# Raw-engine GRU, top-2 routing and SwiGLU experts in one software pipeline over eight 32-step chunks

A Trainium2 kernel in raw Bass, reviewed for correctness before it was run.

## The reference

~~~python
import numpy as np
import jax
import jax.numpy as jnp
def _softmax(x, axis=-1):
    return jax.nn.softmax(x, axis=axis)
def _gelu(x):
    return jax.nn.gelu(x, approximate=True)
def _silu(x):
    return jax.nn.silu(x)
def _sigmoid(x):
    return jax.nn.sigmoid(x)
def _layernorm(x, axis=-1, eps=1e-05):
    m = jnp.mean(x, axis=axis, keepdims=True)
    v = jnp.var(x, axis=axis, keepdims=True)
    return (x - m) / jnp.sqrt(v + eps)
def _scatter_add(tgt, idx, src, axis=0):
    return tgt.at[idx].add(src)
def _segment_sum(src, seg, n):
    return jax.ops.segment_sum(src, seg, n)
kernel_name = 'mk_adaln_ffn_d1_seqx_r4_936328'
def setup_inputs(seed: int=0):
    np.random.seed(seed)
    _w = jnp.asarray
    def _rec_inputs():
        import jax
        import jax.numpy as jnp
        _rk = jax.random.key(seed)
        x = -1.394e-06 + 0.9999 * jax.random.normal(jax.random.fold_in(_rk, 1), (16, 256, 512), jnp.float32)
        _lenS = 256 - jax.random.randint(jax.random.fold_in(_rk, 7), (16,), 0, max(1, 256 // 4) + 1, jnp.int32)
        _lenS2 = 256 - jax.random.randint(jax.random.fold_in(_rk, 8), (16,), 0, max(1, 256 // 4) + 1, jnp.int32)
        cond_2048 = -0.00499425 + 1.0058 * jax.random.normal(jax.random.fold_in(_rk, 11), (16, 512), jnp.float32)
        return (x, cond_2048)
    x, cond_2048 = _rec_inputs()
    def _L0_cond_setup():
        import jax, jax.numpy as jnp
        import numpy as np
        B, T, D = (16, 128, 512)
        key = jax.random.key(seed)
        k0, k1, k2, k3 = jax.random.split(key, 4)
        scale = 1.0 / np.sqrt(D)
        return {'initial_state': jax.random.normal(k0, (B, D), jnp.float32), 'inputs': jax.random.normal(k1, (B, T, D), jnp.float32), 'W_ih': jax.random.normal(k2, (D, 3 * D), jnp.float32) * scale, 'W_hh': jax.random.normal(k3, (D, 3 * D), jnp.float32) * scale, 'b_ih': jnp.zeros((3 * D,), jnp.float32), 'b_hh': jnp.zeros((3 * D,), jnp.float32)}
    _L0_cond_all = _L0_cond_setup()
    _L0_cond_in = {k: v for k, v in _L0_cond_all.items() if k in ('W_ih', 'W_hh', 'b_ih', 'b_hh')}
    del _L0_cond_all
    def _L0_ffn_setup():
        import jax, jax.numpy as jnp
        import numpy as np
        TOP_K = 2
        key = jax.random.key(seed)
        ks = jax.random.split(key, 5)
        B, T, D, E, H = (4, 512, 512, 8, 352)
        s = 1.0 / np.sqrt(D)
        sh = 1.0 / np.sqrt(H)
        return {'x': jax.random.normal(ks[0], (B, T, D), dtype=jnp.float32), 'Wg': jax.random.normal(ks[1], (E, D), dtype=jnp.float32) * s, 'W1': jax.random.normal(ks[2], (E, H, D), dtype=jnp.float32) * s, 'W2': jax.random.normal(ks[3], (E, H, D), dtype=jnp.float32) * s, 'W3': jax.random.normal(ks[4], (E, D, H), dtype=jnp.float32) * sh}
    _L0_ffn_all = _L0_ffn_setup()
    _L0_ffn_in = {k: v for k, v in _L0_ffn_all.items() if k in ('Wg', 'W1', 'W2', 'W3')}
    del _L0_ffn_all
    return {'x': x, 'cond_2048': cond_2048, 'L0_cond_W_ih': _L0_cond_in['W_ih'], 'L0_cond_W_hh': _L0_cond_in['W_hh'], 'L0_cond_b_ih': _L0_cond_in['b_ih'], 'L0_cond_b_hh': _L0_cond_in['b_hh'], 'L0_ffn_Wg': _L0_ffn_in['Wg'], 'L0_ffn_W1': _L0_ffn_in['W1'], 'L0_ffn_W2': _L0_ffn_in['W2'], 'L0_ffn_W3': _L0_ffn_in['W3']}
def reference(x, cond_2048, L0_cond_W_ih, L0_cond_W_hh, L0_cond_b_ih, L0_cond_b_hh, L0_ffn_Wg, L0_ffn_W1, L0_ffn_W2, L0_ffn_W3):
    import jax
    import jax.numpy as jnp
    def _L0_cond_ref(initial_state, inputs, W_ih, W_hh, b_ih, b_hh):
        import jax, jax.numpy as jnp
        import numpy as np
        B, T, D = (16, 128, 512)
        def cell(h, x):
            gi = x @ W_ih + b_ih
            gh = h @ W_hh + b_hh
            i_r, i_z, i_n = jnp.split(gi, 3, axis=-1)
            h_r, h_z, h_n = jnp.split(gh, 3, axis=-1)
            r = jax.nn.sigmoid(i_r + h_r)
            z = jax.nn.sigmoid(i_z + h_z)
            n = jnp.tanh(i_n + r * h_n)
            h_new = (1.0 - z) * n + z * h
            return (h_new, h_new)
        xs = jnp.swapaxes(inputs, 0, 1)
        _, hs = jax.lax.scan(cell, initial_state, xs)
        return jnp.swapaxes(hs, 0, 1)
    def _L0_ffn_ref(x, Wg, W1, W2, W3):
        import jax, jax.numpy as jnp
        import numpy as np
        TOP_K = 2
        E = Wg.shape[0]
        scores = jnp.einsum('btd,ed->bte', x, Wg)
        topk_s, topk_i = jax.lax.top_k(scores, TOP_K)
        probs = jax.nn.softmax(topk_s, axis=-1)
        onehot = (topk_i[..., None] == jnp.arange(E)).astype(x.dtype)
        w = jnp.einsum('btk,btke->bte', probs, onehot)
        y = jnp.zeros_like(x)
        for e in range(E):
            h = jax.nn.silu(jnp.einsum('btd,hd->bth', x, W1[e])) * jnp.einsum('btd,hd->bth', x, W2[e])
            y = y + w[..., e:e + 1] * jnp.einsum('bth,dh->btd', h, W3[e])
        return y
    x = x + _L0_ffn_ref(_L0_cond_ref(cond_2048, x, L0_cond_W_ih, L0_cond_W_hh, L0_cond_b_ih, L0_cond_b_hh), L0_ffn_Wg, L0_ffn_W1, L0_ffn_W2, L0_ffn_W3)
    return x
_drawn_inputs = setup_inputs
def setup_inputs(seed=0):
    import zlib
    import numpy as np
    out = dict(_drawn_inputs(seed))
    spreads = {'L0_cond_b_ih': (0.0, 0.1), 'L0_cond_b_hh': (0.0, 0.323)}
    factors = {'cond_2048': 3.616}
    for name, (base, spread) in spreads.items():
        noise = np.random.default_rng([zlib.crc32(name.encode()), seed]).standard_normal(out[name].shape)
        drawn = base * np.exp(spread * noise) if base else spread * noise
        out[name] = jnp.asarray(drawn.astype(out[name].dtype))
    for name, factor in factors.items():
        out[name] = (out[name] * factor).astype(out[name].dtype)
    return out
~~~

## The kernel

A first version; none has passed the check yet.

The kernel runs the 256-step GRU over 16 sequences while the mixture-of-experts FFN of the previous chunk and the input projection of the next chunk fill the tensor engine between recurrent steps. `BLOCKS` fixes which pieces follow each step, and every engine but GpSimd walks the same schedule with hand-written semaphores. Precision is kept by splitting operands into high and low parts: scaled fp16 pairs for the recurrence, and float32r pairs with three products for the projections and experts. Routing weights pass through a DRAM scratch so that they can be broadcast across partitions.

~~~python
from contextlib import ExitStack
import concourse.bass as bass
from concourse import mybir
F32 = mybir.dt.float32
F32R = mybir.dt.float32r
F16 = mybir.dt.float16
I32 = mybir.dt.int32
U32 = mybir.dt.uint32
ALU = mybir.AluOpType
ACT = mybir.ActivationFunctionType
AX_X = mybir.AxisListType.X
AX_XY = mybir.AxisListType.XY
RMAX = bass.bass_isa.ReduceOp.max
P = 128
def gru_moe_kernel(nc, x_feat, x_tok, h0_feat, w_hh, b_feat, w_gate, w_units, w_inproj, out):
    CHUNKS, _, K, TOK = x_feat.shape
    B = h0_feat.shape[2]
    D = K * P
    M = 3 * K
    E = w_gate.shape[2]
    UNITS = w_units.shape[0]
    PER_E = UNITS // E
    GROUPS = w_inproj.shape[0]
    STEPS = TOK // B
    GS = STEPS // GROUPS
    UG = UNITS // GROUPS
    MG = M // GROUPS
    TT = TOK // P
    W1, W2, W3 = 0, K * P, 2 * K * P
    UCOLS = 3 * K * P
    SPLITS = 3
    assert UG % SPLITS == 0 and UG % 2 == 0 and MG * K * P == UCOLS
    BLOCKS = [
        [("A", 0), ("B", 0), ("G", 0)],
        [("A", 1), ("B", 1), ("Y", 0)],
        [("A", 2), ("B", 2)],
        [("Y", 1), ("A", 3), ("B", 3)],
        [("G", 1), ("Y", 2), ("A", 4)],
        [("B", 4), ("Y", 3)],
        [("A", 5), ("B", 5), ("Y", 4)],
        [("G", 2), ("Y", 5)],
    ]
    assert GS == len(BLOCKS)
    (RZ_A, RZ_B, HN_A, HN_B, R_HN, N_PRE, Z_H, ONE_Z, N_MIX, H_NEW, H_HI, H_LO, H_LOG) = range(1, 14)
    GRU_OPS = 13
    (SILU, GATED, WEIGHTED, HID_LO) = range(1, 5)
    FFN_OPS = 4
    with ExitStack() as ctx:
        def sb(name, shape, dt=F32):
            return ctx.enter_context(nc.sbuf_tensor(name, shape, dt))
        def ps(name, shape):
            return ctx.enter_context(nc.psum_tensor(name, shape, F32))
        def sem(name):
            return ctx.enter_context(nc.semaphore(name))
        ident = sb("ident", [P, P])
        iota_e = sb("iota_e", [P, E])
        zeros_r = sb("zeros_r", [P, P], F32R)
        whh = sb("whh", [P, 2, K, M * P], F16)
        bias = sb("bias", [P, 2, M])
        gi_bias = sb("gi_bias", [P, M])
        bhn = sb("bhn", [P, K, B])
        wg_raw = sb("wg_raw", [P, K, E])
        wg = sb("wg", [P, K, P], F32R)
        mags = sb("mags", [P, 8])
        spare = sb("spare", [P, 1])
        sc = sb("sc", [P, 8])
        h_now = sb("h_now", [P, 2, K, B])
        h_parts = sb("h_parts", [P, K, 2, B], F16)
        h_log = sb("h_log", [P, K, TOK])
        rz1 = sb("rz1", [P, 2 * K, B])
        rz = sb("rz", [P, 2 * K, B])
        rzs = sb("rzs", [P, 2 * K, B])
        hn1 = sb("hn1", [P, K, B])
        hn = sb("hn", [P, K, B])
        rh = sb("rh", [P, K, B])
        npre = sb("npre", [P, K, B])
        nt = sb("nt", [P, K, B])
        zh = sb("zh", [P, K, B])
        omz = sb("omz", [P, K, B])
        nmix = sb("nmix", [P, K, B])
        x_raw = sb("x_raw", [P, K, TOK])
        x_split = sb("x_split", [P, 2, K, TOK], F32R)
        wi_split = sb("wi_split", [P, 2, UCOLS], F32R)
        gi = sb("gi", [P, 2, M, TOK])
        assert M * TOK == K * M * P
        whh_raw = gi[:, 1].rearrange("p a b -> p (a b)").rearrange("p (k m) -> p k m", k=K)
        f_split = sb("f_split", [P, 2, K, TOK], F32R)
        w_raw = sb("w_raw", [P, UCOLS])
        wu_split = sb("wu_split", [P, SPLITS, 2, UCOLS], F32R)
        sig = sb("sig", [P, TOK])
        hid = sb("hid", [P, TOK])
        hid_split = sb("hid_split", [P, 2, 2, TOK], F32R)
        scT = sb("scT", [2 * E, TOK])
        score = sb("score", [P, TT, E])
        score1 = sb("score1", [P, TT, E])
        top = sb("top", [P, TT, 8])
        top_i = sb("top_i", [P, TT, 8], U32)
        top_f = sb("top_f", [P, TT, 8])
        gap = sb("gap", [P, TT])
        prob = sb("prob", [P, 2, TT])
        w_1 = sb("w_1", [P, TT, E])
        w_2 = sb("w_2", [P, TT, E])
        w_te = sb("w_te", [P, TT, E])
        wT = sb("wT", [E, TOK])
        w_exp = sb("w_exp", [P, 2, TOK])
        y_sb = sb("y_sb", [P, TT, D])
        w_dram = nc.dram_tensor("w_scratch", [E, TOK], F32, kind="Internal").ap()
        y_ps = ps("y_ps", [P, TT, 512])
        a_ps = ps("a_ps", [P, 512])
        b_ps = ps("b_ps", [P, 512])
        gh_ps = ps("gh_ps", [P, M, 2, B])
        misc_ps = ps("misc_ps", [P, 512])
        loaded = sem("loaded")
        const_ready = sem("const_ready")
        setup = sem("setup")
        mag_ready = sem("mag_ready")
        gh_ready = sem("gh_ready")
        gru_ops = sem("gru_ops")
        sig_rz = sem("sig_rz")
        tanh_n = sem("tanh_n")
        x_loaded = sem("x_loaded")
        x_hi = sem("x_hi")
        x_lo = sem("x_lo")
        wi_loaded = sem("wi_loaded")
        wi_hi = sem("wi_hi")
        wi_lo = sem("wi_lo")
        gi_mm = sem("gi_mm")
        gi_ready = sem("gi_ready")
        wu_loaded = sem("wu_loaded")
        wu_hi = sem("wu_hi")
        wu_lo = sem("wu_lo")
        wu_used = sem("wu_used")
        a_mm = sem("a_mm")
        b_mm = sem("b_mm")
        sig_a = sem("sig_a")
        ffn_ops = sem("ffn_ops")
        hid_hi = sem("hid_hi")
        f_hi = sem("f_hi")
        f_lo = sem("f_lo")
        score_mm = sem("score_mm")
        route_ops = sem("route_ops")
        score_T = sem("score_T")
        probs = sem("probs")
        w_T = sem("w_T")
        wT_out = sem("wT_out")
        w_loaded = [sem("w_even_loaded"), sem("w_odd_loaded")]
        y_read = sem("y_read")
        xres_loaded = sem("xres_loaded")
        stored = sem("stored")
        SC_W, SC_H, SC_INV, SC_IH, SC_NH, SC_PW, SC_PH = range(7)
        def scale(i):
            return sc[:, i:i + 1]
        def walk(eng, start, group, finish):
            with eng.Fori(0, GROUPS) as g:
                group(-1, g, False, True, False)
            start(0, True, False)
            with eng.Fori(0, GROUPS) as g:
                group(0, g, True, True, False)
            with eng.Fori(1, CHUNKS - 1) as c:
                start(c, True, True)
                with eng.Fori(0, GROUPS) as g:
                    group(c, g, True, True, True)
                finish(c)
            start(CHUNKS - 1, False, True)
            with eng.Fori(0, GROUPS) as g:
                group(CHUNKS - 1, g, True, False, True)
            finish(CHUNKS - 1)
            start(CHUNKS, False, True)
            with eng.Fori(0, GROUPS) as g:
                group(CHUNKS, g, False, False, True)
            finish(CHUNKS)
        def step_no(c, g, s):
            return c * STEPS + g * GS + s
        def unit_no(c, g, u):
            return (c - 1) * UNITS + g * UG + u
        def piece_no(c, g, j):
            return (c + 1) * M + g * MG + j
        def group_no(c, g):
            return (c + 1) * GROUPS + g
        N_ROUTE = 6 + 2 * TT + 3 * TT
        N_SETUP = 20 + E
        def settle(eng):
            if eng is nc.sync:
                eng.wait_ge(const_ready, 2)
            else:
                nc.vector.memset(spare[:], 0.0)
        block = ctx.enter_context(nc.Block())
        @block.sync
        def _(sp):
            sp.dma_start(whh_raw[:], w_hh).then_inc(loaded, 16)
            sp.dma_start(h_now[:, 1], h0_feat).then_inc(loaded, 16)
            sp.dma_start(bias[:], b_feat).then_inc(loaded, 16)
            sp.dma_start(wg_raw[:], w_gate).then_inc(loaded, 16)
            def load_x(n):
                settle(nc.sync)
                sp.wait_ge(x_lo, n)
                sp.dma_start(x_raw[:], x_feat[bass.ds(n, 1)].rearrange("o p k t -> (o p) k t")
                             ).then_inc(x_loaded, 16)
            def start(c, proj, ffn):
                if proj:
                    load_x(c + 1)
            def group(c, g, rec, proj, ffn):
                if proj:
                    settle(nc.sync)
                    sp.wait_ge(wi_lo, group_no(c, g))
                    if ffn:
                        settle(nc.sync)
                        sp.wait_ge(wu_lo, unit_no(c, g, 0))
                    sp.dma_start(w_raw[:], w_inproj[bass.ds(g, 1)].rearrange("o p n -> (o p) n")
                                 ).then_inc(wi_loaded, 16)
                if ffn:
                    for u in range(UG):
                        n = unit_no(c, g, u)
                        settle(nc.sync)
                        sp.wait_ge(wu_lo, n)
                        if proj and u == 0:
                            settle(nc.sync)
                            sp.wait_ge(wi_lo, group_no(c, g) + 1)
                        sp.dma_start(w_raw[:],
                                     w_units[bass.ds(g * UG + u, 1)].rearrange("o p n -> (o p) n")
                                     ).then_inc(wu_loaded, 16)
            load_x(0)
            walk(sp, start, group, lambda c: None)
        @block.gpsimd
        def _(pool):
            nc.gpsimd.memset(ident[:], 0.0).then_inc(const_ready, 1)
            pool.wait_ge(const_ready, 1)
            nc.gpsimd.affine_select(out=ident[:], in_=ident[:], compare_op=ALU.not_equal, fill=1.0,
                                    base=0, pattern=[[-1, P]], channel_multiplier=1
                                    ).then_inc(const_ready, 1)
            pool.wait_ge(const_ready, 2)
            pool.wait_ge(setup, 3)
            nc.gpsimd.partition_all_reduce(mags[:, 4:5], mags[:, 2:3], P, RMAX).then_inc(mag_ready, 1)
            nc.gpsimd.partition_all_reduce(mags[:, 5:6], mags[:, 3:4], P, RMAX).then_inc(mag_ready, 1)
            for f in range(CHUNKS):
                if f:
                    pool.wait_ge(stored, 16 * f)
                pool.dma_start(y_sb[:], x_tok[bass.ds(f * TOK, TOK), :].rearrange(
                    "(t p) d -> p t d", p=P)).then_inc(xres_loaded, 16)
                pool.wait_ge(route_ops, N_ROUTE * (f + 1))
                if f:
                    for e in range(2):
                        pool.wait_ge(w_loaded[e], 16 * (E // 2) * f)
                pool.dma_start(w_dram, wT[:]).then_inc(wT_out, 16)
                pool.wait_ge(wT_out, 16 * (f + 1))
                for e in range(E):
                    n = f * UNITS + (e - 1) * PER_E
                    if e == 0:
                        pool.wait_ge(ffn_ops, FFN_OPS * (f * UNITS + 1))
                    if e > 1:
                        pool.wait_ge(ffn_ops, FFN_OPS * (n + 1))
                    pool.dma_start(w_exp[:, e % 2], w_dram[e:e + 1, :].to_broadcast([P, TOK])
                                   ).then_inc(w_loaded[e % 2], 16)
                pool.wait_ge(y_read, TT * (f + 1))
                pool.dma_start(out[bass.ds(f * TOK, TOK), :].rearrange("(t p) d -> p t d", p=P),
                               y_sb[:]).then_inc(stored, 16)
            pool.wait_ge(stored, 16 * CHUNKS)
        @block.scalar
        def _(act):
            def start(c, proj, ffn):
                if proj:
                    split_x(c + 1)
                if ffn:
                    f = c - 1
                    act.wait_ge(gru_ops, GRU_OPS * STEPS * c)
                    act.wait_ge(b_mm, UNITS * f)
                    nc.scalar.copy(f_split[:, 0], h_log[:]).then_inc(f_hi, 1)
                    act.wait_ge(route_ops, (N_ROUTE) * f + N_ROUTE - 3 * TT - 1)
                    nc.scalar.activation(prob[:, 0], gap[:], ACT.Sigmoid).then_inc(probs, 1)
                    nc.scalar.activation(prob[:, 1], gap[:], ACT.Sigmoid, scale=-1.0).then_inc(probs, 1)
            def split_x(n):
                act.wait_ge(x_loaded, 16 * (n + 1))
                act.wait_ge(gi_mm, M * n)
                nc.scalar.copy(x_split[:, 0], x_raw[:]).then_inc(x_hi, 1)
            def split_wi(c, g):
                act.wait_ge(wi_loaded, 16 * (group_no(c, g) + 1))
                act.wait_ge(gi_mm, piece_no(c, g, 0))
                nc.scalar.copy(wi_split[:, 0], w_raw[:]).then_inc(wi_hi, 1)
            def split_wu(c, g, u):
                n = unit_no(c, g, u)
                act.wait_ge(wu_loaded, 16 * (n + 1))
                act.wait_ge(wu_used, n + 1)
                nc.scalar.copy(wu_split[:, u % SPLITS, 0], w_raw[:]).then_inc(wu_hi, 1)
            def group(c, g, rec, proj, ffn):
                if proj:
                    split_wi(c, g)
                if ffn:
                    split_wu(c, g, 0)
                for s in range(GS):
                    if rec:
                        t = step_no(c, g, s)
                        act.wait_ge(gru_ops, GRU_OPS * t + RZ_B)
                        nc.scalar.activation(rzs[:], rz[:], ACT.Sigmoid).then_inc(sig_rz, 1)
                        act.wait_ge(gru_ops, GRU_OPS * t + N_PRE)
                        nc.scalar.activation(nt[:], npre[:], ACT.Tanh).then_inc(tanh_n, 1)
                    for kind, i in BLOCKS[s]:
                        if kind == "G" and proj:
                            n = piece_no(c, g, i)
                            act.wait_ge(gi_mm, n + 1)
                            nc.scalar.activation(gi[:, bass.ds((c + 1) % 2, 1), bass.ds(g * MG + i, 1), :],
                                                 misc_ps[:], ACT.Identity,
                                                 bias=gi_bias[:, bass.ds(g * MG + i, 1)]
                                                 ).then_inc(gi_ready, 1)
                        if kind == "A" and ffn:
                            n = unit_no(c, g, i)
                            act.wait_ge(a_mm, n + 1)
                            nc.scalar.activation(sig[:], a_ps[:], ACT.Sigmoid, scale=scale(SC_IH)
                                                 ).then_inc(sig_a, 1)
                            if i + 1 < UG:
                                split_wu(c, g, i + 1)
                        if kind == "B" and ffn:
                            n = unit_no(c, g, i)
                            act.wait_ge(ffn_ops, FFN_OPS * (n + 1) + WEIGHTED)
                            act.wait_ge(wu_used, n + 2)
                            nc.scalar.copy(hid_split[:, i % 2, 0], hid[:]).then_inc(hid_hi, 1)
            act.wait_ge(setup, N_SETUP)
            split_x(0)
            walk(act, start, group, lambda c: None)
        @block.vector
        def _(dve):
            done = [0]
            def chain(ins):
                done[0] += 1
                ins.then_inc(setup, 1)
                dve.wait_ge(setup, done[0])
            V = nc.vector
            dve.sem_inc(ffn_ops, FFN_OPS)
            dve.wait_ge(loaded, 64)
            chain(V.tensor_reduce(mags[:, 2:3], whh_raw[:], AX_XY, ALU.max, apply_absolute_value=True))
            chain(V.tensor_reduce(mags[:, 3:4], h_now[:, 1], AX_XY, ALU.max, apply_absolute_value=True))
            chain(V.tensor_scalar(mags[:, 3:4], mags[:, 3:4], 1.0, None, ALU.max))
            dve.wait_ge(mag_ready, 2)
            chain(V.tensor_scalar(mags[:, 4:6], mags[:, 4:6], 2.0 ** -40, None, ALU.max))
            chain(V.tensor_scalar(sc[:, SC_PW:SC_PH + 1].bitcast(I32), mags[:, 4:6].bitcast(I32),
                                  0x7F800000, None, ALU.bitwise_and))
            chain(V.tensor_scalar(sc[:, SC_W:SC_H + 1].bitcast(I32), sc[:, SC_PW:SC_PH + 1].bitcast(I32),
                                  -1.0, float((127 + 14 + 127) << 23), ALU.mult, ALU.add))
            chain(V.tensor_scalar(sc[:, SC_IH:SC_IH + 1], scale(SC_PH), 2.0 ** -14, None, ALU.mult))
            chain(V.tensor_scalar(sc[:, SC_INV:SC_INV + 1], scale(SC_PW), 2.0 ** -14, scale(SC_IH),
                                  ALU.mult, ALU.mult))
            chain(V.tensor_scalar(sc[:, SC_NH:SC_NH + 1], scale(SC_H), -1.0, None, ALU.mult))
            chain(V.tensor_scalar(whh[:, 0], whh_raw[:], scale(SC_W), None, ALU.mult))
            chain(V.scalar_tensor_tensor(out=whh[:, 1], in0=whh_raw[:], scalar=scale(SC_W),
                                         in1=whh[:, 0], op0=ALU.mult, op1=ALU.subtract))
            chain(V.tensor_scalar(h_now[:, 0], h_now[:, 1], scale(SC_H), None, ALU.mult))
            chain(V.tensor_copy(h_parts[:, :, 0], h_now[:, 0]))
            chain(V.tensor_tensor(h_parts[:, :, 1], h_now[:, 0], h_parts[:, :, 0], ALU.subtract))
            chain(V.tensor_copy(gi_bias[:], bias[:, 0]))
            chain(V.tensor_tensor(gi_bias[:, 0:2 * K], bias[:, 0, 0:2 * K], bias[:, 1, 0:2 * K], ALU.add))
            chain(V.tensor_copy(bhn[:], bias[:, 1, 2 * K:M].unsqueeze(2).to_broadcast([P, K, B])))
            chain(V.memset(zeros_r[:].bitcast(F32), 0.0))
            for k in range(K):
                V.tensor_copy(wg[:, k], zeros_r[:].bitcast(F32))
            for e in range(E):
                chain(V.memset(iota_e[:, e:e + 1], float(e)))
            chain(V.tensor_copy(wg[:, :, 0:E], wg_raw[:]))
            chain(V.tensor_tensor(wg[:, :, E:2 * E], wg_raw[:], wg[:, :, 0:E].bitcast(F32), ALU.subtract))
            assert done[0] == N_SETUP, done[0]
            def split_x(n):
                dve.wait_ge(x_hi, n + 1)
                V.tensor_tensor(x_split[:, 1], x_raw[:], x_split[:, 0].bitcast(F32), ALU.subtract
                                ).then_inc(x_lo, 1)
            def split_wi(c, g):
                dve.wait_ge(wi_hi, group_no(c, g) + 1)
                V.tensor_tensor(wi_split[:, 1], w_raw[:], wi_split[:, 0].bitcast(F32), ALU.subtract
                                ).then_inc(wi_lo, 1)
            def split_wu(c, g, u):
                dve.wait_ge(wu_hi, unit_no(c, g, u) + 1)
                V.tensor_tensor(wu_split[:, u % SPLITS, 1], w_raw[:],
                                wu_split[:, u % SPLITS, 0].bitcast(F32), ALU.subtract
                                ).then_inc(wu_lo, 1)
            def route(f):
                base = N_ROUTE * f
                n = [0]
                def op(ins, wait=True):
                    ins.then_inc(route_ops, 1)
                    n[0] += 1
                    if wait:
                        dve.wait_ge(route_ops, base + n[0])
                dve.wait_ge(score_mm, f + 1)
                op(V.tensor_copy(scT[:], misc_ps[0:2 * E, :]), False)
                dve.wait_ge(score_T, f + 1)
                halves = misc_ps[:, 0:TT * 2 * E].rearrange("p (t e) -> p t e", t=TT)
                op(V.tensor_scalar(score1[:], halves[:, :, 0:E], scale(SC_IH), None, ALU.mult))
                op(V.scalar_tensor_tensor(out=score[:], in0=halves[:, :, E:2 * E], scalar=scale(SC_IH),
                                          in1=score1[:], op0=ALU.mult, op1=ALU.add))
                settle(nc.vector)
                for t in range(TT):
                    op(V.max(top[:, t], score[:, t]), t == TT - 1)
                settle(nc.vector)
                for t in range(TT):
                    op(V.max_index(top_i[:, t], top[:, t], score[:, t]), t == TT - 1)
                op(V.tensor_copy(top_f[:], top_i[:]))
                op(V.tensor_tensor(gap[:], top[:, :, 0], top[:, :, 1], ALU.subtract))
                dve.wait_ge(probs, 2 * (f + 1))
                for t in range(TT):
                    op(V.tensor_scalar(w_1[:, t], iota_e[:], top_f[:, t, 0:1], prob[:, 0, t:t + 1],
                                       ALU.is_equal, ALU.mult), False)
                for t in range(TT):
                    op(V.tensor_scalar(w_2[:, t], iota_e[:], top_f[:, t, 1:2], prob[:, 1, t:t + 1],
                                       ALU.is_equal, ALU.mult), t == TT - 1)
                for t in range(TT):
                    op(V.tensor_tensor(w_te[:, t], w_1[:, t], w_2[:, t], ALU.add), False)
                dve.wait_ge(w_T, f + 1)
                dve.wait_ge(wT_out, 16 * f)
                op(V.tensor_copy(wT[:], misc_ps[0:E, :]), False)
                assert n[0] == N_ROUTE, n[0]
            def start(c, proj, ffn):
                if proj:
                    split_x(c + 1)
                if ffn:
                    f = c - 1
                    dve.wait_ge(f_hi, f + 1)
                    V.tensor_tensor(f_split[:, 1], h_log[:], f_split[:, 0].bitcast(F32), ALU.subtract
                                    ).then_inc(f_lo, 1)
                    route(f)
            def gru_step(c, g, s):
                t = step_no(c, g, s)
                now, new = s % 2, (s + 1) % 2
                at = g * (GS * B) + s * B
                gi_c = gi[:, bass.ds(c % 2, 1), :, bass.ds(at, B)].rearrange("p o m b -> p (o m) b")
                inv = scale(SC_INV)
                def after(k):
                    dve.wait_ge(gru_ops, GRU_OPS * t + k)
                def op(ins):
                    ins.then_inc(gru_ops, 1)
                if s == 0:
                    dve.wait_ge(gi_ready, M * (c + 1))
                dve.wait_ge(gh_ready, t + 1)
                op(V.scalar_tensor_tensor(out=rz1[:], in0=gh_ps[:, 0:2 * K, 0, :], scalar=inv,
                                          in1=gi_c[:, 0:2 * K], op0=ALU.mult, op1=ALU.add))
                after(RZ_A)
                op(V.scalar_tensor_tensor(out=rz[:], in0=gh_ps[:, 0:2 * K, 1, :], scalar=inv,
                                          in1=rz1[:], op0=ALU.mult, op1=ALU.add))
                op(V.scalar_tensor_tensor(out=hn1[:], in0=gh_ps[:, 2 * K:M, 0, :], scalar=inv,
                                          in1=bhn[:], op0=ALU.mult, op1=ALU.add))
                after(HN_A)
                op(V.scalar_tensor_tensor(out=hn[:], in0=gh_ps[:, 2 * K:M, 1, :], scalar=inv,
                                          in1=hn1[:], op0=ALU.mult, op1=ALU.add))
                after(HN_B)
                dve.wait_ge(sig_rz, t + 1)
                op(V.tensor_tensor(rh[:], rzs[:, 0:K], hn[:], ALU.mult))
                after(R_HN)
                op(V.tensor_tensor(npre[:], rh[:], gi_c[:, 2 * K:M], ALU.add))
                op(V.tensor_tensor(zh[:], rzs[:, K:2 * K], h_now[:, now], ALU.mult))
                op(V.tensor_scalar(omz[:], rzs[:, K:2 * K], scale(SC_NH), scale(SC_H), ALU.mult, ALU.add))
                after(ONE_Z)
                dve.wait_ge(tanh_n, t + 1)
                op(V.tensor_tensor(nmix[:], nt[:], omz[:], ALU.mult))
                after(N_MIX)
                op(V.tensor_tensor(h_now[:, new], nmix[:], zh[:], ALU.add))
                after(H_NEW)
                op(V.tensor_copy(h_parts[:, :, 0], h_now[:, new]))
                after(H_HI)
                op(V.tensor_tensor(h_parts[:, :, 1], h_now[:, new], h_parts[:, :, 0], ALU.subtract))
                op(V.tensor_copy(h_log[:, :, bass.ds(at, B)], h_now[:, new]))
            def group(c, g, rec, proj, ffn):
                if proj:
                    split_wi(c, g)
                if ffn:
                    split_wu(c, g, 0)
                for s in range(GS):
                    if rec:
                        gru_step(c, g, s)
                    for kind, i in BLOCKS[s] if ffn else []:
                        n = unit_no(c, g, i)
                        if kind == "A":
                            dve.wait_ge(sig_a, n + 1)
                            dve.wait_ge(ffn_ops, FFN_OPS * (n + 1))
                            V.scalar_tensor_tensor(out=hid[:], in0=a_ps[:], scalar=scale(SC_IH),
                                                   in1=sig[:], op0=ALU.mult, op1=ALU.mult
                                                   ).then_inc(ffn_ops, 1)
                            if i + 1 < UG:
                                split_wu(c, g, i + 1)
                        if kind == "B":
                            at = FFN_OPS * (n + 1)
                            dve.wait_ge(b_mm, n + 1)
                            dve.wait_ge(ffn_ops, at + SILU)
                            V.scalar_tensor_tensor(out=hid[:], in0=b_ps[:], scalar=scale(SC_IH),
                                                   in1=hid[:], op0=ALU.mult, op1=ALU.mult
                                                   ).then_inc(ffn_ops, 1)
                            e = i // PER_E
                            if i % PER_E == 0:
                                dve.wait_ge(w_loaded[e], 16 * ((c - 1) * (E // 2) + g + 1))
                            dve.wait_ge(ffn_ops, at + GATED)
                            V.tensor_tensor(hid[:], hid[:], w_exp[:, e],
                                            ALU.mult).then_inc(ffn_ops, 1)
                            dve.wait_ge(hid_hi, n + 1)
                            V.tensor_tensor(hid_split[:, i % 2, 1], hid[:],
                                            hid_split[:, i % 2, 0].bitcast(F32), ALU.subtract
                                            ).then_inc(ffn_ops, 1)
            def finish(c):
                f = c - 1
                dve.wait_ge(wu_used, SPLITS + UNITS * (f + 1))
                dve.wait_ge(xres_loaded, 16 * (f + 1))
                for t in range(TT):
                    V.tensor_tensor(y_sb[:, t], y_ps[:, t], y_sb[:, t], ALU.add).then_inc(y_read, 1)
            split_x(0)
            walk(dve, start, group, finish)
        @block.tensor
        def _(pe):
            PARTS = ((0, 0), (0, 1), (1, 0))
            pe.sem_inc(wu_used, SPLITS)
            def recur(c, g, s):
                t = step_no(c, g, s)
                pe.wait_ge(gru_ops, GRU_OPS * t)
                for m in range(M):
                    for k in range(K):
                        for part in range(2):
                            mm = pe.matmul(gh_ps[:, m].rearrange("p a b -> p (a b)"),
                                           whh[:, part, k, m * P:(m + 1) * P],
                                           h_parts[:, k].rearrange("p a b -> p (a b)"),
                                           start=(k == 0 and part == 0), stop=(k == K - 1 and part == 1))
                mm.then_inc(gh_ready, 1)
            def project(c, g, j):
                n = piece_no(c, g, j)
                if j == 0:
                    pe.wait_ge(x_lo, c + 2)
                    pe.wait_ge(wi_lo, group_no(c, g) + 1)
                pe.wait_ge(gi_ready, n)
                for i, (a, b) in enumerate(PARTS):
                    for k in range(K):
                        mm = pe.matmul(misc_ps[:], wi_split[:, a, (j * K + k) * P:(j * K + k + 1) * P],
                                       x_split[:, b, k], start=(i == 0 and k == 0),
                                       stop=(i == 2 and k == K - 1))
                mm.then_inc(gi_mm, 1)
            def up(c, g, u, dst, col, signal):
                n = unit_no(c, g, u)
                if signal is a_mm:
                    pe.wait_ge(wu_lo, n + 1)
                    pe.wait_ge(ffn_ops, FFN_OPS * n + SILU)
                else:
                    pe.wait_ge(ffn_ops, FFN_OPS * n + GATED)
                for i, (a, b) in enumerate(PARTS):
                    for k in range(K):
                        mm = pe.matmul(dst[:], wu_split[:, u % SPLITS, a, col + k * P:col + (k + 1) * P],
                                       f_split[:, b, k], start=(i == 0 and k == 0),
                                       stop=(i == 2 and k == K - 1))
                mm.then_inc(signal, 1)
            def down(c, g, u):
                n = unit_no(c, g, u)
                pe.wait_ge(ffn_ops, FFN_OPS * (n + 1) + HID_LO)
                for t in range(TT):
                    for a, b in PARTS:
                        mm = pe.matmul(y_ps[:, t], hid_split[:, u % 2, a, t * P:(t + 1) * P],
                                       wu_split[:, u % SPLITS, b, W3:W3 + D],
                                       start=False, stop=True, skip_group_check=True)
                mm.then_inc(wu_used, 1)
            def start(c, proj, ffn):
                if not ffn:
                    return
                f = c - 1
                pe.wait_ge(y_read, TT * f)
                for t in range(TT):
                    pe.matmul(y_ps[:, t], zeros_r[:], wg[:].rearrange("p k n -> p (k n)"), start=True, stop=True,
                              skip_group_check=True)
                pe.wait_ge(f_lo, f + 1)
                pe.wait_ge(gi_ready, M * (c + 1) if not isinstance(c, int) or c < CHUNKS else M * CHUNKS)
                for b in range(2):
                    for k in range(K):
                        mm = pe.matmul(misc_ps[:], wg[:, k], f_split[:, b, k],
                                       start=(b == 0 and k == 0), stop=(b == 1 and k == K - 1))
                mm.then_inc(score_mm, 1)
                pe.wait_ge(route_ops, N_ROUTE * f + 1)
                for t in range(TT):
                    mm = pe.matmul(misc_ps[:, t * 2 * E:(t + 1) * 2 * E], scT[:, t * P:(t + 1) * P],
                                      ident[0:2 * E, 0:2 * E])
                mm.then_inc(score_T, 1)
                pe.wait_ge(route_ops, N_ROUTE * (f + 1) - 1)
                for t in range(TT):
                    mm = pe.matmul(misc_ps[0:E, t * P:(t + 1) * P], w_te[:, t], ident[:])
                mm.then_inc(w_T, 1)
            def group(c, g, rec, proj, ffn):
                for s in range(GS):
                    if rec:
                        recur(c, g, s)
                    for kind, i in BLOCKS[s]:
                        if kind == "G" and proj:
                            project(c, g, i)
                        elif kind == "A" and ffn:
                            up(c, g, i, a_ps, W1, a_mm)
                        elif kind == "B" and ffn:
                            up(c, g, i, b_ps, W2, b_mm)
                        elif kind == "Y" and ffn:
                            down(c, g, i)
            pe.wait_ge(setup, N_SETUP)
            pe.wait_ge(const_ready, 2)
            walk(pe, start, group, lambda c: None)
def kernel(x, cond_2048, L0_cond_W_ih, L0_cond_W_hh, L0_cond_b_ih, L0_cond_b_hh,
           L0_ffn_Wg, L0_ffn_W1, L0_ffn_W2, L0_ffn_W3):
    import numpy as np
    import concourse.bacc as bacc
    from concourse import mybir as mb
    from concourse.bass_utils import run_bass_kernel_spmd
    x = np.asarray(x)
    B, T, D = x.shape
    K, M = D // P, 3 * D // P
    E, H, _ = np.asarray(L0_ffn_W1).shape
    STEPS, GROUPS = 32, 4
    CHUNKS, TOK = T // STEPS, STEPS * B
    HP = -(-H // P)
    x_tok = np.ascontiguousarray(x.transpose(1, 0, 2)).reshape(T * B, D)
    x_feat = np.ascontiguousarray(x_tok.reshape(CHUNKS, TOK, K, P).transpose(0, 3, 2, 1))
    def feat(w):
        return np.ascontiguousarray(w.reshape(K, P, -1).transpose(1, 0, 2))
    def padded(w):
        out = np.zeros((E, HP * P, D), w.dtype)
        out[:, :H] = w
        return out.reshape(E * HP, P, D)
    w1, w2 = padded(np.asarray(L0_ffn_W1)), padded(np.asarray(L0_ffn_W2))
    w3 = padded(np.asarray(L0_ffn_W3).transpose(0, 2, 1))
    def up_unit(w):
        return w.reshape(-1, P, K, P).transpose(0, 3, 2, 1).reshape(-1, P, K * P)
    w_units = np.ascontiguousarray(np.concatenate([up_unit(w1), up_unit(w2), w3], axis=2))
    w_ih = np.asarray(L0_cond_W_ih)
    w_inproj = np.ascontiguousarray(
        w_ih.reshape(K, P, GROUPS, M // GROUPS, P).transpose(2, 1, 3, 0, 4)).reshape(GROUPS, P, -1)
    b_feat = np.ascontiguousarray(
        np.stack([np.asarray(L0_cond_b_ih), np.asarray(L0_cond_b_hh)]).reshape(2, M, P).transpose(2, 0, 1))
    arrays = {
        "x_feat": x_feat,
        "x_tok": x_tok,
        "h0_feat": feat(np.asarray(cond_2048).T),
        "w_hh": feat(np.asarray(L0_cond_W_hh)),
        "b_feat": b_feat,
        "w_gate": feat(np.asarray(L0_ffn_Wg).T),
        "w_units": w_units,
        "w_inproj": w_inproj,
    }
    nc = bacc.Bacc("TRN2", target_bir_lowering=False, num_devices=1, dynamic_dma_scratch_size=8192)
    args = [nc.dram_tensor(f"in_{n}", a.shape, mb.dt.from_np(a.dtype), kind="ExternalInput").ap()
            for n, a in arrays.items()]
    y = nc.dram_tensor("out_y", (T * B, D), mb.dt.float32, kind="ExternalOutput").ap()
    gru_moe_kernel(nc, *args, y)
    r = run_bass_kernel_spmd(nc, [{f"in_{n}": a for n, a in arrays.items()}], core_ids=[0])
    return np.ascontiguousarray(r.results[0]["out_y"].reshape(T, B, D).transpose(1, 0, 2))
~~~

## The check

The check is the build for the chip, then a run in the instruction-level simulator with its race detector on. The run must end, and the outputs must be finite and agree with the reference within bounds. The ways it can end:

A. it passes
B. a data race: two accesses to the same memory (SBUF, PSUM or DRAM) that nothing orders, a PSUM bank conflict among them
C. a semaphore race: a wait that different increments can meet, or an increment or clear that is not ordered with a wait and can change what the wait sees
D. deadlock or hang: instructions wait on each other for ever, whether the build finds the cycle, the simulator stops, or the run times out
E. NaN or inf turns up in an output or on the way
F. wrong values: finite, but they differ from the reference by more than the check allows
G. a read of memory that was never written or still holds another tile's data, or an access out of bounds
H. the build refuses the kernel: no space, an operand or instruction that the hardware rules do not allow, or a check of the builder such as low-precision accumulation
I. the chip stops the program with an error

## The review, before the run

Sizes are K=4, M=12, TT=4, UNITS=24, UG=6, MG=3, GS=8 and CHUNKS=8.

**Space.** The SBUF tensors sum to about 215,970 bytes per partition. With `dynamic_dma_scratch_size=8192`, about 221,000 bytes remain, so the kernel fits with about 5 KB to spare. PSUM takes y_ps (4 banks) plus a, b, gh and misc, exactly 8 banks. This assumes that `gh_ps` (1,536 bytes) is padded to a whole bank; otherwise `misc_ps` straddles two.

**Recurrence.** PE waits for `GRU_OPS * t`, so `gh_ps` and `h_parts` are free. DVE waits `gh_ready` t+1 and orders each read-after-write with `after(...)`. ACT waits at RZ_B and N_PRE. `h_now` alternates by s%2, and GS is even, so parity holds across groups. `gi` alternates by chunk. Before ACT overwrites the older half, it has waited for a `gru_ops` value past the previous chunk. The `whh_raw` alias on `gi[:, 1]` is dead once `setup` reaches N_SETUP.

**Setup.** There are 18 chained operations, 8 iota memsets and 2 final operations, making 28 = 20+E. The four unchained `V.tensor_copy(wg[:, k], ...)` calls precede eight waited memsets on the same in-order engine, so the later `wg` writes follow them.

**Weights.** `w_raw` is shared by projection and expert loads. SP waits `wi_lo` and `wu_lo` before each reload. Slot n%3 of `wu_split` needs the down-projection of unit n-3: `wu_used` ≥ n+1 with the initial 3 gives exactly that. `hid_split` needs unit n-2, and `n + 2` gives it. In `BLOCKS`, Y0 precedes the unit 3 split, Y1 precedes A3 and Y2 precedes A4, so no circular wait appears.

**FFN.** The initial `ffn_ops` of 4 makes `FFN_OPS * n + SILU` mean that unit n-1 has read `a_ps`; the GATED form does the same for `b_ps`. `sig` and `hid` are protected transitively.

**Routing.** The operations count 1+2+4+4+2+4+4+4+1 = 26 = N_ROUTE. ACT waits for 13, where `gap` is done. PE waits for 25, where `w_te` is done. `misc_ps` passes among PE, DVE and ACT. The last DVE read, the `wT` copy, precedes `split_wi` in DVE order, and `project` waits on `wi_lo`. Before scoring, PE waits `gi_ready` ≥ M*(c+1), capped at M*CHUNKS. No two engines touch that bank unordered.

**w_exp and DRAM.** Expert e≥2 waits until expert e-2's units are done. Each `w_loaded` semaphore therefore has one DMA in flight, and DVE's value f*4+g+1 matches. `w_dram` is rewritten only after all eight broadcasts of the previous chunk have landed. `y_sb` is guarded by `stored`, `xres_loaded` and `y_read`.

**Accumulation.** The Trainium skill's PSUM page says a `first_mm` matmul clears written-bits over the whole bank. Each `gh_ps` group closes before the next opens, and `y_ps` is opened by one zero matmul per bank, so `start=False` adds correctly.

**Numerics.** The exponent arithmetic (268<<23 minus exponent bits) is exact in fp32. Scaled values stay below 2^15, safe in fp16. `SC_IH` and `SC_INV` are the right inverses. Near ties in top-2 are the only amplifier, with score errors near 1e-6.

**Layouts.** The x_feat, w_inproj and w_units packing matches the slices used. All matmul contractions check.

**Least trusted.** Builder rules are less certain than synchronisation. `zeros_r` feeds a float32r matmul but is written as fp32 by `V.memset(zeros_r[:].bitcast(F32), 0.0)`; a rule that producers must round would refuse it, although zero needs no rounding. ACT writes a [P,1,1,512] view of `gi` from a [P,512] input, with a register-addressed bias, which a strict shape check could reject. Neither is shown to be illegal.

Chances: A 51%, B 8%, C 4%, D 4%, E 1%, F 7%, G 2%, H 21%, I 2%.

Forecast: A

## The result

The version passed the check.

## Why

The run passed. No variant with a part removed is shown, so the breakages below are read from the code and not run.

**Expert weight slots.** `pe.sem_inc(wu_used, SPLITS)` starts the count at 3 and each down-projection adds 1. In `split_wu`, ACT waits `act.wait_ge(wu_used, n + 1)`, which means at least n-2 down-projections, so units 0 to n-3 are finished. Unit n reuses the slot of unit n-3, because UG=6 is a multiple of 3. With `n` in place of `n + 1`, this wait by itself would cover units 0 to n-4 and no longer unit n-3. In this schedule ACT has by then also waited for `a_mm` of unit n-1, which PE issues after the down-projection of unit n-3, so PE's order would still cover the slot.

**Expert counts.** `ffn_ops` starts at 4 through `dve.sem_inc(ffn_ops, FFN_OPS)`, and unit n then moves it from 4(n+1) to 4(n+2). Unit 0's "A" matmul waits for 0 + SILU = 1. Without the initial increment PE would wait there for DVE's first product. DVE would wait for ACT's `sig_a`, and ACT for PE's `a_mm`. The count also relies on each A in `BLOCKS` being followed by its own B before the next A, and the rows, read in order, keep that.

**Schedule order.** After A4, ACT prepares unit 5 and needs Y2, which stands before A4 in `[("G", 1), ("Y", 2), ("A", 4)]`. If Y2 and Y3 both stood in row 6, counting from 0, they would come after `recur` for s=6 in PE's order. That `recur` waits for GRU step 5. DVE would stand before step 5, in `split_wu` for unit 5, waiting for ACT, and ACT would wait for the group's third down-projection. If Y2 alone moved there, Y3 in row 5 would supply the count instead, and ACT could overwrite slot 2 before Y2 read it.

**Routing weights in flight.** Experts 0 and 1 may be loading together, so the even and odd loads use separate `w_loaded` semaphores. From e=2 on, Pool waits for `FFN_OPS * (n + 1)`, when expert e-2 has been consumed, and only then issues the next load of that parity. The Trainium skill's page "DMA: Bandwidth & Descriptors" says that two DMAs in flight on one semaphore can satisfy a wait before the first has landed. One shared semaphore would open that hole.

**The shared bank.** `misc_ps` holds projections, scores and two transposes. Before scoring, PE waits `gi_ready` for every projection issued so far. While DVE runs `route`, PE waits for counts 1 and 25 of 26. The last reader is the `wT` copy, op 26. `split_wi` follows it in DVE order, and PE's next projection waits `wi_lo`. In the last chunks, which have no projection, the next scoring waits `f_lo`, which also follows it.

**The alias.** `whh_raw` lies in `gi[:, 1]`. ACT first writes that half in chunk 0, after waiting `N_SETUP` = 28, by which time DVE has read the raw weights for the last time.

**Scales.** Hidden state and expert inputs carry the power of two `SC_H`. `SC_IH` removes it in the scores, the sigmoid argument and both gate products, and `omz` carries `SC_H` so that it matches `zh`. Dropping one factor would give finite wrong values.

**Space.** The SBUF tensors come to about 216,000 bytes per partition. With `dynamic_dma_scratch_size=8192` the room is about 221,000 bytes; a 16 KiB reserve would leave about 212,800, too little.

**Not settled.** The pass shows that the builder accepted the fp32 `memset` behind `zeros_r` and the ACT write into a four-dimensional `gi` view, but not which rule allows them. It does not show whether the `settle` calls are needed: on SP they repeat a wait that is already met after its first use, and on DVE they write a spare column. The margin against the error bound is not shown either.

## On a chip

The Trainium skill's page "ScalarE: Activation LUTs" gives sigmoid and tanh only to a table error budget, so on a chip small errors could carry through 256 recurrent steps and flip a near-tied top-2 choice. How closely the simulator models those tables and the float32r products is not shown, and no chip run is shown.

## The review in hindsight

The forecast was right. The step that decided it was turning the waits into numbers: "Slot n%3 of `wu_split` needs the down-projection of unit n-3: `wu_used` ≥ n+1 with the initial 3 gives exactly that", followed by the check of `BLOCKS` for circular waits and of `misc_ps` from reader to next writer. Those supported the low chances it gave to races and deadlock.

The two doubts it kept open, `V.memset(zeros_r[:].bitcast(F32), 0.0)` and ACT's write into the `gi` view, were builder questions that the code alone could not answer. The build accepted both, and the review said that neither was shown to be illegal.

There are some real gaps. "The x_feat, w_inproj and w_units packing matches the slices used" and "All matmul contractions check" are verdicts without an index worked out, although a swapped axis would give finite wrong values. The padding of `gh_ps` to a whole bank stayed an assumption. The `settle` helper, which puts an extra wait or write before many operations, was not discussed; its first use on SP waits for `const_ready`, which Pool raises before its own wait on `setup`, so it cannot block for ever.

## What to carry to other kernels

In a hand-synchronised pipeline with one shared schedule, turn each wait into the last finished unit, counting initial increments and checking that the increments come in unit order, and compare it with the slot distance of the buffer being reused. Then check that the unit waited for stands early enough in every engine's order. Give DMAs that can be in flight together separate semaphores, or wait only for their full total. When one PSUM bank serves several phases, follow it from each last reader to the next writer, including the final trips where some phases are missing.
